# A change to a kernel

A Trainium2 kernel in Tile for eight cores. Each change is traced through the code before it is run; then its result is given, and at the end why.

## The inputs

From the reference program:

~~~python
kernel_name = 'mk_recurrent_d1_jaxref_r4_e8a0e9'
~~~

The reference program's inputs, by name, type and shape, before any split over the cores:

~~~text
L0_attn_x: bfloat16 [16, 512, 256]
L0_attn_w_in: bfloat16 [768, 256]
L0_attn_b_in: bfloat16 [768]
L0_attn_w_out: bfloat16 [256, 256]
L0_attn_b_out: bfloat16 [256]
L0_ffn_gate_w: bfloat16 [8, 256]
L0_ffn_w_gate: bfloat16 [8, 128, 256]
L0_ffn_w_up: bfloat16 [8, 128, 256]
L0_ffn_w_down: bfloat16 [8, 256, 128]
~~~

## The kernel

This version passes the check below.

~~~python
from concourse import mybir, masks, bass
from concourse.libnrt import get_dma_mask_from_physical, logical_to_physical_core_id, PhysicalAddress
CORE = ("core_a", "core_b", "hbm")
BF = mybir.dt.bfloat16
F32 = mybir.dt.float32
ALU = mybir.AluOpType
ACT = mybir.ActivationFunctionType
AX = mybir.AxisListType
SYNC = mybir.DependencyInfo(mybir.DependencyClass.Sync, mybir.DependencyReason.DATA)
FULL = 128 * 128
NT = 15
def input_shard_spec():
    return {"L0_attn_x": (CORE, None, None), "L0_ffn_w_gate": (CORE, None, None),
            "L0_ffn_w_up": (CORE, None, None), "L0_ffn_w_down": (CORE, None, None)}
def kernel(tc, ins, outs):
    nc = tc.nc
    x, out = ins["L0_attn_x"], outs[0]
    xv = x.rearrange("b (t p) d -> p (b t) d", p=128)
    ov = out.rearrange("(r b) (t p) d -> p r (b t) d", p=128, b=2)
    from contextlib import ExitStack
    with ExitStack() as es:
        const = es.enter_context(tc.sbuf_pool(name="const", bufs=1))
        work = es.enter_context(tc.sbuf_pool(name="work", bufs=2))
        ppool = es.enter_context(tc.sbuf_pool(name="pp", bufs=4))
        psA = es.enter_context(tc.psum_pool(name="psA", bufs=2))
        psB = es.enter_context(tc.psum_pool(name="psB", bufs=2))
        psM = es.enter_context(tc.psum_pool(name="psM", bufs=2))
        xs = const.tile([128, 8, 256], BF, name="xs")
        win_n = const.tile([128, 6, 256], BF, name="win_n")
        wiv = ins["L0_attn_w_in"].rearrange("(e p) d -> p e d", p=128)
        gw_n = const.tile([8, 256], BF, name="gw_n")
        we_n = const.tile([128, 6, 128], BF, name="we_n")
        wout_n = const.tile([128, 2, 256], BF, name="wout_n")
        bq_n = const.tile([128, 2], BF, name="bq_n")
        bv_n = const.tile([128, 2], BF, name="bv_n")
        bo_n = const.tile([1, 256], BF, name="bo_n")
        nc.sync.dma_start(out=xs[:, 0:2, :], in_=xv[:, 0:2, :])
        nc.scalar.dma_start(out=win_n[:, 0:4, :], in_=wiv[:, 0:4, :])
        nc.sync.dma_start(out=xs[:, 2:4, :], in_=xv[:, 2:4, :])
        nc.scalar.dma_start(out=bq_n[:], in_=ins["L0_attn_b_in"][0:256].rearrange("(e p) -> p e", p=128))
        nc.sync.dma_start(out=xs[:, 4:8, :], in_=xv[:, 4:8, :])
        nc.scalar.dma_start(out=gw_n[:], in_=ins["L0_ffn_gate_w"][:, :])
        nc.sync.dma_start(out=we_n[:, 0:2, :], in_=ins["L0_ffn_w_gate"].rearrange("o i (k d) -> i (o k) d", k=2))
        nc.scalar.dma_start(out=we_n[:, 2:4, :], in_=ins["L0_ffn_w_up"].rearrange("o i (k d) -> i (o k) d", k=2))
        nc.sync.dma_start(out=we_n[:, 4:6, :], in_=ins["L0_ffn_w_down"].rearrange("o (k p) i -> p (o k) i", p=128))
        nc.sync.dma_start(out=win_n[:, 4:6, :], in_=wiv[:, 4:6, :])
        nc.sync.dma_start(out=wout_n[:], in_=ins["L0_attn_w_out"].rearrange("(e p) d -> p e d", p=128))
        nc.sync.dma_start(out=bv_n[:], in_=ins["L0_attn_b_in"][512:768].rearrange("(e p) -> p e", p=128))
        nc.sync.dma_start(out=bo_n[:], in_=ins["L0_attn_b_out"].rearrange("(o d) -> o d", o=1))
        E = mybir.EngineType
        ms = es.enter_context(ExitStack())
        acts = ExitStack()
        acts.enter_context(tc.manual_schedule(engines={E.Activation}))
        hs = ExitStack()
        hs.enter_context(tc.manual_schedule(engines={E.DVE, E.Pool}))
        ident = const.tile([128, 128], BF, name="ident")
        masks.make_identity(nc, ident[:])
        shift = const.tile([128, 1], F32, name="shift")
        nc.vector.memset(shift[:], -64.0)
        mh = const.tile([128, 8], F32, name="mh")
        nc.vector.memset(mh[:], -0.5)
        ones = const.tile([128, 128], BF, name="ones")
        nc.vector.memset(ones[:], 1.0)
        mV = const.tile([128, 4], F32, name="mV")
        it = const.tile([128, 8], F32, name="it")
        nc.gpsimd.iota(it[:], [[1, 8]], base=-8, channel_multiplier=0, allow_small_or_imprecise_dtypes=True)
        pidx = const.tile([128, 1], mybir.dt.int32, name="pidx")
        nc.gpsimd.iota(pidx[:], [[0, 1]], base=0, channel_multiplier=1)
        hidx = const.tile([128, 1], mybir.dt.int32, name="hidx")
        nc.vector.tensor_scalar(hidx[:], pidx[:], 4, 3, ALU.logical_shift_right, ALU.bitwise_and)
        hf = const.tile([128, 1], F32, name="hf")
        nc.vector.tensor_copy(hf[:], hidx[:])
        for v in range(4):
            nc.vector.tensor_scalar(mV[:, v:v + 1], hf[:], float(v), None, ALU.is_equal)
        keep = const.tile([128, 2, 128], BF, name="keep")
        nc.gpsimd.affine_select(keep[:, 0, :], ones[:], pattern=[[1, 128]], compare_op=ALU.is_ge, fill=0.0, base=0, channel_multiplier=-1)
        nc.gpsimd.affine_select(keep[:, 1, :], ones[:], pattern=[[-1, 128]], compare_op=ALU.is_ge, fill=0.0, base=0, channel_multiplier=1)
        utri = const.tile([128, 128], BF, name="utri")
        nc.gpsimd.affine_select(utri[:], ones[:], pattern=[[1, 128]], compare_op=ALU.is_gt, fill=0.0, base=0, channel_multiplier=-1)
        k128 = const.tile([128, 8], F32, name="k128")
        nc.gpsimd.iota(k128[:], [[128, 8]], base=0, channel_multiplier=0, allow_small_or_imprecise_dtypes=True)
        jidx = const.tile([128, NT], F32, name="jidx")
        nc.gpsimd.iota(jidx[:], [[1, NT]], base=0, channel_multiplier=0, allow_small_or_imprecise_dtypes=True)
        ltri = const.tile([128, 8, 8], F32, name="ltri")
        nc.gpsimd.memset(ltri[:], 1.0)
        nc.gpsimd.affine_select(ltri[:], ltri[:], pattern=[[1, 8], [-1, 8]], compare_op=ALU.is_gt, fill=0.0, base=0, channel_multiplier=0)
        xd = nc.dram_tensor("xd", [NT * 128, 256], BF)
        yd = nc.dram_tensor("yd", [NT * 128, 256], BF)
        zt = const.tile([128, 256], BF, name="zt")
        nc.gpsimd.memset(zt[:], 0.0)
        def zero_xd():
            nc.gpsimd.dma_start(out=xd.rearrange("(j p) d -> p j d", p=128), in_=zt[:].unsqueeze(1).to_broadcast([128, NT, 256]))
        front = [0]
        def wtile(shape, dt):
            front[0] += 1
            if front[0] % 2 and ("moe" not in stored or "moe_done" in stored):
                return psM.tile(shape, dt, tag="w", name="wm")
            return psB.tile(shape, dt, tag="w", name="wb")
        stored = {}
        deferred = []
        def defer(f):
            if slots[0]:
                deferred.append(f)
            else:
                f()
        slots = [False]
        def evac(dst, src):
            nc.vector.tensor_copy(dst, src)
        stats = const.tile([128, 8, 6], F32, name="stats")
        mv = const.tile([128, 8, 2], F32, name="mv")
        rstd = const.tile([128, 8], F32, name="rstd")
        ve = const.tile([128, 8], F32, name="ve")
        xn = const.tile([128, 8, 256], BF, name="xn")
        xT = const.tile([128, 2, 8, 128], BF, name="xT")
        xnT = const.tile([128, 2, 8, 128], BF, name="xnT")
        def tposes(dst, src, p, copy):
            ps = wtile([128, 2, 2, 128], BF)
            for j in range(2):
                for dk in range(2):
                    nc.tensor.transpose(ps[:, dk, j, :], src[:, 2 * p + j, dk * 128:(dk + 1) * 128], ident[:])
            if copy is evac:
                evac(dst[:, :, 2 * p:2 * p + 2, :], ps[:])
            else:
                defer(lambda: copy(dst[:, :, 2 * p:2 * p + 2, :], ps[:]))
        def bn(p):
            for t in range(2 * p, 2 * p + 2):
                nc.vector.bn_stats(stats[:, t, :], xs[:, t, :])
        def agg(p):
            ts = slice(2 * p, 2 * p + 2)
            for t in range(2 * p, 2 * p + 2):
                nc.vector.bn_aggr(mv[:, t, :], stats[:, t, :])
            nc.vector.tensor_scalar(ve[:, ts], mv[:, ts, 1], 1e-5, None, ALU.add)
            nc.gpsimd.tensor_tensor(rstd[:, ts], ve[:, ts], mh[:, ts], ALU.pow)
        normed = set()
        def normalise(p):
            if p in normed:
                return
            normed.add(p)
            for t in range(2 * p, 2 * p + 2):
                nc.vector.tensor_scalar(xn[:, t, :], xs[:, t, :], mv[:, t, 0:1], rstd[:, t:t + 1], ALU.subtract, ALU.mult)
        def norm(p):
            normalise(p)
            tposes(xnT, xn, p, nc.scalar.copy if p < 2 else evac)
        def norm_w(t):
            if t in (4, 6):
                normalise(t // 2)
            xweight(t)
        winT = const.tile([128, 2, 6, 128], BF, name="winT")
        woT = const.tile([128, 2, 2, 128], BF, name="woT")
        bq = const.tile([128, 2], F32, name="bq")
        qT = const.tile([128, 2, 1024], BF, name="qT")
        kX = const.tile([128, 4, 2, 1024], BF, name="kX")
        v1 = const.tile([128, 8, 16, 17], BF, name="v1")
        co = const.tile([128, 256], BF, name="co")
        def win_qk():
            ps = wtile([128, 2, 4, 128], BF)
            for e in (0, 2, 1, 3):
                for dk in range(2):
                    nc.tensor.transpose(ps[:, dk, e, :], win_n[:, e, dk * 128:(dk + 1) * 128], ident[:])
            nc.scalar.copy(winT[:, :, 0:4, :], ps[:])
        def win_vo():
            ps = wtile([128, 2, 4, 128], BF)
            for e in range(2):
                for dk in range(2):
                    nc.tensor.transpose(ps[:, dk, e, :], win_n[:, 4 + e, dk * 128:(dk + 1) * 128], ident[:])
                    nc.tensor.transpose(ps[:, dk, 2 + e, :], wout_n[:, e, dk * 128:(dk + 1) * 128], ident[:])
            evac(winT[:, :, 4:6, :], ps[:, :, 0:2, :])
            evac(woT[:], ps[:, :, 2:4, :])
        kfull = const.tile([128, 2, 1024], BF, name="kfull")
        def kproj(p, et):
            sl = slice(256 * p, 256 * p + 256)
            ps = wtile([128, 256], F32)
            for dk in range(2):
                nc.tensor.matmul(ps[:], winT[:, dk, 2 + et, :], xnT[:, dk, 2 * p:2 * p + 2, :], start=dk == 0, stop=dk == 1)
            def out(copy):
                copy(kfull[:, et, sl], ps[:])
                for v in range(4):
                    nc.vector.tensor_scalar(kX[:, v, et, sl], kfull[:, et, sl], mV[:, v:v + 1], None, ALU.mult)
            if p < 2:
                defer(lambda: out(nc.scalar.copy))
            else:
                out(nc.vector.tensor_copy)
        def qproj(p, et):
            sl = slice(256 * p, 256 * p + 256)
            pq = wtile([128, 256], F32)
            for dk in range(2):
                nc.tensor.matmul(pq[:], winT[:, dk, et, :], xnT[:, dk, 2 * p:2 * p + 2, :], start=dk == 0, stop=dk == 1)
            if p < 2:
                defer(lambda: nc.scalar.activation(qT[:, et, sl], pq[:], ACT.Identity, bias=bq[:, et:et + 1]))
            else:
                nc.vector.tensor_scalar(qT[:, et, sl], pq[:], bq[:, et:et + 1], None, ALU.add)
        def qk(p, et):
            kproj(p, et)
            qproj(p, et)
        def vproj(p):
            t = 2 * p
            ps = wtile([128, 2, 256], F32)
            for j in range(2):
                for dk in range(2):
                    nc.tensor.matmul(ps[:, j, :], xnT[:, dk, t + j, :], winT[:, dk, 4:6, :], start=dk == 0, stop=dk == 1)
            src = ps[:].rearrange("p j (h c) -> p j h c", c=16)
            evac(v1[:, t:t + 2, :, 0:16], src)
        def co_row():
            ps = wtile([1, 256], F32)
            for dk in range(2):
                nc.tensor.matmul(ps[:], bv_n[:, dk:dk + 1], woT[:, dk, :, :], start=dk == 0, stop=False)
            nc.tensor.matmul(ps[:], ones[0:1, 0:1], bo_n[:], start=False, stop=True)
            nc.vector.tensor_copy(co[0:1, :], ps[:])
        xw = const.tile([128, 8, 256], BF, name="xw")
        rw = const.tile([128, 8], F32, name="rw")
        slot = const.tile([128, 8], mybir.dt.uint32, name="slot")
        eid = const.tile([128, NT], mybir.dt.int32, name="eid")
        R8 = [128, 8, 8]
        gwT = const.tile([128, 2, 8], BF, name="gwT")
        def gw_t():
            psg = wtile([128, 2, 8], BF)
            for dk in range(2):
                nc.tensor.transpose(psg[:, dk, :], gw_n[:, dk * 128:(dk + 1) * 128], ident[0:8, 0:8])
            evac(gwT[:], psg[:])
        def routing():
            lg = wtile([128, 9, 8], F32)
            for t in range(8):
                for dk in range(2):
                    nc.tensor.matmul(lg[:, t, :], xT[:, dk, t, :], gwT[:, dk, :], start=dk == 0, stop=dk == 1)
            for dk in range(2):
                nc.tensor.matmul(lg[:, 8, :], ones[:], gwT[:, dk, :], start=dk == 0, stop=dk == 1)
            G = const.tile([128, 8], F32, name="G")
            nc.vector.tensor_copy(G[:], lg[:, 8, :])
            yield 0
            with tc.high_priority():
                L = const.tile(R8, F32, name="L")
                nc.vector.tensor_tensor(L[:], G[:].unsqueeze(1).to_broadcast(R8), mv[:, :, 0:1].to_broadcast(R8), ALU.mult)
                nc.vector.tensor_tensor(L[:], lg[:, 0:8, :], L[:], ALU.subtract)
                top = const.tile([128, 8], F32, name="top")
                nc.vector.tensor_reduce(top[:], L[:], AX.X, ALU.max)
                eq = const.tile(R8, F32, name="eq")
                nc.vector.tensor_tensor(eq[:], L[:], top[:].unsqueeze(2).to_broadcast(R8), ALU.is_equal)
                nc.vector.tensor_tensor(eq[:], eq[:], it[:].unsqueeze(1).to_broadcast(R8), ALU.mult)
                first = const.tile([128, 8], F32, name="first")
                nc.vector.tensor_reduce(first[:], eq[:], AX.X, ALU.min)
                oh = const.tile(R8, BF, name="oh")
                nc.vector.tensor_tensor(oh[:], it[:].unsqueeze(1).to_broadcast(R8), first[:].unsqueeze(2).to_broadcast(R8), ALU.is_equal)
                rk = wtile([128, 9, 8], F32)
                nc.tensor.matmul(rk[:, 0:8, :], utri[:], oh[:], start=True, stop=False, skip_group_check=True)
                for t in range(8):
                    if t == 0:
                        nc.tensor.matmul(rk[:, 8, :], ones[:], oh[:, 0, :], start=False, stop=False, skip_group_check=True)
                        nc.tensor.matmul(rk[:, 1:8, :], ones[:], oh[:, 0:1, :].to_broadcast([128, 7, 8]), start=False, stop=False, skip_group_check=True)
                    else:
                        nc.tensor.matmul(rk[:, t + 1:9, :], ones[:], oh[:, t:t + 1, :].to_broadcast([128, 8 - t, 8]), start=False, stop=t == 7, skip_group_check=True)
                z = const.tile([128, 8], F32, name="z")
                nc.vector.tensor_tensor(z[:], top[:], rstd[:], ALU.mult)
                tot = const.tile([128, 8], F32, name="tot")
                nc.vector.tensor_copy(tot[:], rk[:, 8, :])
                tmp = const.tile(R8, F32, name="tmp")
                nc.vector.tensor_tensor(tmp[:], tot[:].unsqueeze(2).to_broadcast(R8), k128[:].unsqueeze(1).to_broadcast(R8), ALU.is_gt)
                ce = const.tile([128, 8], F32, name="ce")
                nc.vector.tensor_reduce(ce[:], tmp[:], AX.X, ALU.add)
                nc.vector.tensor_tensor(tmp[:], ltri[:], ce[:].unsqueeze(1).to_broadcast(R8), ALU.mult)
                be = const.tile([128, 8], F32, name="be")
                nc.vector.tensor_reduce(be[:], tmp[:], AX.X, ALU.add)
                b128 = const.tile([128, 8], F32, name="b128")
                nc.vector.tensor_scalar(b128[:], be[:], 128.0, None, ALU.mult)
                tmp2 = const.tile(R8, F32, name="tmp2")
                nc.vector.tensor_tensor(tmp2[:], rk[:, 0:8, :], b128[:].unsqueeze(1).to_broadcast(R8), ALU.add)
                nc.vector.tensor_tensor(tmp2[:], tmp2[:], oh[:], ALU.mult)
                sf = const.tile([128, 8], F32, name="sf")
                nc.vector.tensor_reduce(sf[:], tmp2[:], AX.X, ALU.add)
                nc.vector.tensor_copy(slot[:], sf[:])
                nc.vector.tensor_tensor(be[:], be[:], ce[:], ALU.add)
                R15 = [128, NT, 8]
                tmp3 = const.tile(R15, F32, name="tmp3")
                nc.vector.tensor_tensor(tmp3[:], jidx[:].unsqueeze(2).to_broadcast(R15), be[:].unsqueeze(1).to_broadcast(R15), ALU.is_ge)
                ef = const.tile([128, NT], F32, name="ef")
                nc.vector.tensor_reduce(ef[:], tmp3[:], AX.X, ALU.add)
                nc.vector.tensor_scalar(eid[:], ef[:], 7.0, None, ALU.min)
            yield 3
            nc.scalar.activation(rw[:], z[:], ACT.Tanh, scale=0.5)
            nc.vector.tensor_scalar(rw[:], rw[:], 0.5, 0.5, ALU.mult, ALU.add)
        scat = []
        def xweight(t):
            nc.vector.tensor_scalar(xw[:, t, :], xn[:, t, :], rw[:, t:t + 1], None, ALU.mult)
        def scatter(t):
            i = nc.gpsimd.indirect_dma_start(out=xd[:, :], out_offset=bass.IndirectOffsetOnAxis(ap=slot[:, t:t + 1], axis=0), in_=xw[:, t, :], in_offset=None)
            for p in scat:
                tc.declare_no_dep(i.ins, p.ins.name, reason="slots are unique")
            scat.append(i)
        wmine = const.tile([128, 768], BF, name="wmine")
        wall = const.tile([128, 8, 768], BF, name="wall")
        def wexp():
            ps = wtile([128, 6, 128], BF)
            for i in range(6):
                nc.tensor.transpose(ps[:, i, :], we_n[:, i, :], ident[:])
            def share():
                evac(wmine[:].rearrange("p (i c) -> p i c", c=128), ps[:])
                with tc.collective(replica_groups=[list(range(8))], shared_outs=[wall[:]], sems=1) as cc:
                    cc.remote_dma_broadcast_einops(wall[:], wmine[:], remote_sem=cc.sems[0], repeat="R p f -> S p R f")
                    cc.wait_inc(cc.sems[0], 16, acquire=[wall[:]])
            share()
        xsrt = const.tile([128, NT, 256], BF, name="xsrt")
        ysil = const.tile([128, NT, 256], BF, name="ysil")
        gt = const.tile([128, 8, 256], BF, name="gt")
        groups = [(0, 4), (4, 8), (8, 12), (12, 15)]
        regs = {}
        def moe_load():
            for g0, g1 in groups:
                ld = nc.sync.dma_start(out=xsrt[:, g0:g1, :], in_=xd[g0 * 128:g1 * 128, :].rearrange("(j p) d -> p j d", p=128))
                for p in scat:
                    tc.add_manual_dep(ld.ins, p.ins.name, SYNC, reason="sorted rows")
            _, vals = nc.values_load_multi_w_load_instructions(eid[0:1, 0:NT], engines=[mybir.EngineType.PE], min_val=0, max_val=7,
                                                               skip_runtime_bounds_check_because="clamped to 0..7 above")
            for j in range(NT):
                regs[j] = vals[j]
        pairs = [(j, min(j + 2, NT)) for j in range(0, NT, 2)]
        live = {}
        def moe_t(p):
            g0, g1 = pairs[p]
            n = g1 - g0
            ps = psB.tile([128, 2, 2, 128], BF, tag="w", name="wt")
            for j in range(n):
                for dk in range(2):
                    nc.tensor.transpose(ps[:, dk, j, :], xsrt[:, g0 + j, dk * 128:(dk + 1) * 128], ident[:])
            xsT = live[p, "x"] = work.tile([128, 2, 2, 128], BF, tag="xsT", name="xsT")
            evac(xsT[:, :, 0:n, :], ps[:, :, 0:n, :])
        def moe_gu(p):
            g0, g1 = pairs[p]
            gu = live[p, "gu"] = psM.tile([128, 2, 2, 128], F32, tag="w", name="gu")
            xsT = live.pop((p, "x"))
            for j in range(g1 - g0):
                for i in range(2):
                    for dk in range(2):
                        o = 256 * i + 128 * dk
                        nc.tensor.matmul(gu[:, i, j, :], wall[:, bass.ds(regs[g0 + j], 1), o:o + 128], xsT[:, dk, j, :], start=dk == 0, stop=dk == 1)
        def moe_h(p):
            g0, g1 = pairs[p]
            n = g1 - g0
            gu = live.pop((p, "gu"))
            th = work.tile([128, 2, 128], F32, tag="th")
            nc.scalar.activation(th[:, 0:n, :], gu[:, 0, 0:n, :], ACT.Tanh, scale=0.5)
            hh = live[p, "h"] = work.tile([128, 2, 128], BF, tag="hh", bufs=3, name="hh")
            nc.vector.scalar_tensor_tensor(th[:, 0:n, :], th[:, 0:n, :], 1.0, gu[:, 0, 0:n, :], ALU.add, ALU.mult)
            nc.vector.tensor_tensor(hh[:, 0:n, :], th[:, 0:n, :], gu[:, 1, 0:n, :], ALU.mult)
        def moe_y(p):
            g0, g1 = pairs[p]
            hh = live.pop((p, "h"))
            yp = live[p, "y"] = psM.tile([128, 2, 256], F32, tag="w", name="yp")
            for j in range(g1 - g0):
                nc.tensor.matmul(yp[:, j, :], hh[:, j, :], wall[:, bass.ds(regs[g0 + j], 1), 512:768], start=True, stop=True)
        def moe_s(p):
            g0, g1 = pairs[p]
            n = g1 - g0
            yp = live.pop((p, "y"))
            ty = work.tile([128, 2, 256], F32, tag="ty")
            nc.scalar.activation(ty[:, 0:n, :], yp[:, 0:n, :], ACT.Tanh, scale=0.25)
            nc.vector.scalar_tensor_tensor(ysil[:, g0:g1, :], ty[:, 0:n, :], 1.0, yp[:, 0:n, :], ALU.add, ALU.mult)
            if p % 2:
                g0 -= 2
                nc.sync.dma_start(out=yd[g0 * 128:g1 * 128, :].rearrange("(j p) d -> p j d", p=128), in_=ysil[:, g0:g1, :])
        def moe_pipe():
            n = len(pairs)
            for k in range(2 * n + 5):
                for f, at in ((moe_s, 6), (moe_h, 3), (moe_y, 5), (moe_gu, 2), (moe_t, 0)):
                    if k >= at and (k - at) % 2 == 0 and (k - at) // 2 < n:
                        f((k - at) // 2)
                yield
        def gather(t):
            nc.gpsimd.indirect_dma_start(out=gt[:, t, :], out_offset=None, in_=yd[:, :], in_offset=bass.IndirectOffsetOnAxis(ap=slot[:, t:t + 1], axis=0))
        NCH = 8
        mine = const.tile([128, NCH, 256], BF, name="mine")
        recv = [const.tile([128, 8, 1, 256], BF, name=f"recv{i}") for i in range(NCH)]
        P = {}
        ops = [(b, kt, et, v) for b in range(2) for kt in range(4) for et in range(2) for v in range(4)]
        PS = {}
        def span(kt):
            return max(kt - 1, 0), min(kt + 2, 4)
        def score(i):
            b, kt, et, v = ops[i]
            g0, g1 = span(kt)
            n = (g1 - g0) * 128
            ps = PS[i] = psA.tile([128, 2, 512], F32, tag="s", name="s")
            for j in range(2):
                r = 64 * j
                nc.tensor.matmul(ps[:, j, 0:n], kX[r:r + 64, v, et, b * 512 + kt * 128:b * 512 + kt * 128 + 128],
                                 qT[r:r + 64, et, b * 512 + g0 * 128:b * 512 + g1 * 128], start=True, stop=True)
        def expo(i, on_dve):
            b, kt, et, v = ops[i]
            g0, g1 = span(kt)
            n = (g1 - g0) * 128
            if (b, kt) not in P:
                P[(b, kt)] = ppool.tile([128, 16, 384], BF, tag="P", name="P")
            Pt = P[(b, kt)]
            h0 = et * 8 + v
            off = (g0 - (kt - 1)) * 128
            nc.scalar.activation(Pt[:, h0:h0 + 5:4, off:off + n], PS.pop(i)[:, :, 0:n], ACT.Exp, bias=shift[:, 0:1], scale=0.25)
            if (b, kt, et) == (1, 3, 1):
                blk = Pt[:, h0:h0 + 5:4, 0:128]
                nc.vector.tensor_tensor(blk, blk, keep[:, 0:1, :].to_broadcast([128, 2, 128]), ALU.mult)
            elif v == 3:
                hs = slice(et * 8, et * 8 + 8)
                for side in range(2):
                    if kt == 3 * side:
                        continue
                    blk = Pt[:, hs, 256 * side:256 * side + 128]
                    if on_dve:
                        nc.vector.tensor_tensor(blk, blk, keep[:, side:side + 1, :].to_broadcast([128, 8, 128]), ALU.mult)
                    else:
                        sg = 2 * side - 1
                        nc.gpsimd.affine_select(blk, blk, pattern=[[0, 8], [-sg, 128]], compare_op=ALU.is_ge, fill=0.0, base=0, channel_multiplier=sg)
        sbuf_s = const.tile([128, 8, 256], F32, name="sbuf_s")
        ctxs = {}
        rds = const.tile([128, 8, 16], F32, name="rds")
        flags = const.tile([128, 8], F32, name="flags")
        def check_rows(cc):
            cl = work.tile([128, 8, 16], F32, tag="sg", name="cl")
            nc.vector.tensor_scalar(cl[:], rds[:], 1e-33, 1e31, ALU.max, ALU.min)
            nc.vector.tensor_tensor(cl[:], cl[:], rds[:], ALU.is_equal)
            cb = const.tile([128, 1], BF, name="cb")
            with nc.allow_low_precision(reason="counts up to 128"):
                nc.vector.tensor_reduce(cb[:], cl[:], AX.XY, ALU.add)
            pf = psB.tile([128, 1], F32, tag="w", name="pf")
            nc.tensor.matmul(pf[:], ones[:], cb[:], start=True, stop=True)
            fm = const.tile([128, 1], F32, name="fm")
            nc.vector.tensor_copy(fm[:], pf[:])
            cc.remote_dma_broadcast_einops(flags[:], fm[:], remote_sem=cc.sems[NCH], repeat="R p f -> S p (R f)")
            cc.wait_inc(cc.sems[NCH], 16, acquire=[flags[:]])
        def fallback():
            st = ppool.tile([128, 16, 384], BF, tag="P", name="st")
            kf, qf, vf, mf, xf = st[:, 0:8, :], st[:, 8, 0:256], st[:, 9:12, 0:272], st[:, 12, :], st[:, 13, 0:256]
            fb = ppool.tile([128, 16, 384], BF, tag="P", name="fb")
            mk = fb[:, 14:16, :].rearrange("p a b -> p (a b)")
            nc.vector.memset(mk[:, 128:512], 0.0)
            nc.vector.memset(mk[:, 0:128], -1e30)
            nc.vector.memset(mk[:, 512:640], -1e30)
            for d in (1, 3):
                sg = 2 - d
                nc.gpsimd.affine_select(mk[:, 128 * d:128 * d + 128], mk[:, 128 * d:128 * d + 128], pattern=[[sg, 128]],
                                        compare_op=ALU.is_ge, fill=-1e30, base=0, channel_multiplier=-sg)
            with tc.For_i(0, 2) as b, tc.For_i(0, 2) as half:
                for j2 in range(2):
                    tq = b * 4 + half * 2 + j2
                    k0 = b * 512 + half * 128
                    nc.vector.tensor_copy(qf.rearrange("p (e q) -> p e q", e=2), qT[:, :, bass.ds(b * 512 + half * 256 + j2 * 128, 128)])
                    nc.vector.tensor_copy(kf.rearrange("p (v e) k -> p v e k", e=2), kX[:, :, :, bass.ds(k0, 384)])
                    nc.vector.tensor_copy(vf, v1[:, bass.ds(b * 4 + half, 3), :, :].rearrange("p t h c -> p t (h c)"))
                    nc.vector.tensor_copy(mf, mk[:, bass.ds((2 - j2) * 128 - half * 128, 384)])
                    nc.vector.tensor_copy(xf.unsqueeze(1), xn[:, bass.ds(tq, 1), :])
                    cp = psM.tile([128, 16, 17], F32, tag="w", name="fcp")
                    for g in range(8):
                        et, v = g // 4, g % 4
                        ps = psA.tile([128, 2, 512], F32, tag="s", name="fs")
                        for j in range(2):
                            r = 64 * j
                            nc.tensor.matmul(ps[:, j, 0:384], qf[r:r + 64, et * 128:et * 128 + 128], kf[r:r + 64, 2 * v + et, :], start=True, stop=False)
                        for j in range(2):
                            nc.tensor.matmul(ps[:, j, 0:384], ident[:], mf, start=False, stop=True)
                        mx = work.tile([128, 2], F32, tag="rd", name="mx")
                        nc.vector.tensor_reduce(mx[:], ps[:, :, 0:384], AX.X, ALU.max)
                        nc.vector.tensor_scalar(mx[:], mx[:], -0.25, None, ALU.mult)
                        pq = fb[:, 4 * (g % 2):4 * (g % 2) + 2, :]
                        for j in range(2):
                            nc.scalar.activation(pq[:, j, :], ps[:, j, 0:384], ACT.Exp, bias=mx[:, j:j + 1], scale=0.25)
                        pt = psB.tile([128, 2, 3, 128], BF, tag="w", name="fpt")
                        pk = fb[:, 4 * (g % 2) + 2:4 * (g % 2) + 4, :]
                        for j in range(2):
                            for k in range(3):
                                nc.tensor.transpose(pt[:, j, k, :], pq[:, j, k * 128:(k + 1) * 128], ident[:])
                        nc.vector.tensor_copy(pk, pt[:].rearrange("p j k c -> p j (k c)"))
                        for j in range(2):
                            h = et * 8 + v + 4 * j
                            for k in range(3):
                                nc.tensor.matmul(cp[:, h, :], pk[:, j, k * 128:(k + 1) * 128], vf[:, k, 17 * h:17 * h + 17], start=k == 0, stop=k == 2)
                    rd = work.tile([128, 16], F32, tag="fr", name="fr")
                    nc.vector.reciprocal(rd[:], cp[:, :, 16])
                    ctx = work.tile([128, 16, 16], BF, tag="ctx", name="ctx")
                    nc.vector.tensor_tensor(ctx[:], cp[:, :, 0:16], rd[:].unsqueeze(2).to_broadcast([128, 16, 16]), ALU.mult)
                    cf = ctx[:].rearrange("p a b -> p (a b)")
                    pc = psB.tile([128, 2, 128], BF, tag="w", name="fpc")
                    for dk in range(2):
                        nc.tensor.transpose(pc[:, dk, :], cf[:, dk * 128:(dk + 1) * 128], ident[:])
                    cT = work.tile([128, 2, 128], BF, tag="cT")
                    nc.vector.tensor_copy(cT[:], pc[:])
                    po = psB.tile([128, 256], F32, tag="w", name="fpo")
                    nc.tensor.matmul(po[:], ident[:], xf, start=True, stop=False)
                    nc.tensor.matmul(po[:], ones[:], co[:], start=False, stop=False)
                    for dk in range(2):
                        nc.tensor.matmul(po[:], cT[:, dk, :], woT[:, dk, :, :], start=False, stop=dk == 1)
                    sg = work.tile([128, 1, 256], F32, tag="sg", name="fsg")
                    nc.vector.scalar_tensor_tensor(sg[:], po[:].unsqueeze(1), 0.25, gt[:, bass.ds(tq, 1), :], ALU.mult, ALU.mult)
                    nc.vector.tensor_tensor(mine[:, bass.ds(tq, 1), :], sg[:], xs[:, bass.ds(tq, 1), :], ALU.add)
            with tc.collective(replica_groups=[list(range(8))], shared_outs=[r[:] for r in recv], sems=NCH) as cc:
                for t in range(8):
                    send(cc, t)
        def weigh(t, cp):
            rd = rds[:, t, :]
            nc.vector.reciprocal(rd, cp[:, :, 16])
            ctx = ctxs[t] = work.tile([128, 16, 16], BF, tag="ctx", name="ctx")
            nc.vector.tensor_tensor(ctx[:], cp[:, :, 0:16], rd.unsqueeze(2).to_broadcast([128, 16, 16]), ALU.mult)
        def pv(t, cp, heads):
            b, qt = t // 4, t % 4
            kts = [k for k in (qt - 1, qt, qt + 1) if 0 <= k < 4]
            for h in heads:
                for k in kts:
                    o = (qt - (k - 1)) * 128
                    nc.tensor.matmul(cp[:, h, :], P[(b, k)][:, h, o:o + 128], v1[:, b * 4 + k, h, :], start=k == kts[0], stop=k == kts[-1])
        def finish_a(t):
            cp = wtile([128, 16, 17], F32)
            pv(t, cp, range(8))
            yield 0
            pv(t, cp, range(8, 16))
            weigh(t, cp)
            yield 1
        def out_bias(t, po):
            nc.tensor.matmul(po[:], ident[:], xn[:, t, :], start=True, stop=False)
            nc.tensor.matmul(po[:], ones[:], co[:], start=False, stop=False)
        def finish_b(t, po=None):
            cf = ctxs[t][:].rearrange("p a b -> p (a b)")
            ps = wtile([128, 2, 128], BF)
            for dk in range(2):
                nc.tensor.transpose(ps[:, dk, :], cf[:, dk * 128:(dk + 1) * 128], ident[:])
            cT = work.tile([128, 2, 128], BF, tag="cT")
            nc.vector.tensor_copy(cT[:], ps[:])
            yield 1
            if po is None:
                po = wtile([128, 256], F32)
                out_bias(t, po)
            for dk in range(2):
                nc.tensor.matmul(po[:], cT[:, dk, :], woT[:, dk, :, :], start=False, stop=dk == 1)
            if t < SPLIT and not (t in gathered and now[0] >= gathered[t] + 3):
                nc.vector.tensor_copy(sbuf_s[:, t, :], po[:])
                stored[t] = 1
            else:
                combine(t, po[:])
            yield
        done = {}
        gathered = {}
        def send(cc, i):
            (nc.scalar if i >= 6 else nc.sync).dma_start(out=ov[:, 0, i, :], in_=mine[:, i, :])
            for arm in tc.SwitchCoreId([mybir.EngineType.Pool, mybir.EngineType.SP]):
                rank = arm.logical % 8
                base = arm.logical - rank
                phys = [logical_to_physical_core_id(base + r, arm.node_id_4, trn_type="TRN2") for r in range(8)]
                if rank == 0:
                    cc.wait_entry_barrier(synchronizes=[recv[i][:]])
                    inc = sum(bin(get_dma_mask_from_physical(phys[r], phys[0])).count("1") for r in range(1, 8))
                    cc.wait_inc(cc.sems[i], inc, acquire=[recv[i][:]])
                    nc.sync.dma_start(out=ov[:, 1:8, i, :], in_=recv[i][:, 1:8, 0, :])
                else:
                    pa = PhysicalAddress.from_phys(phys[0], node_id=arm.node_id_4)
                    cc.remote_dma(recv[i][:, rank, :, :], mine[:, i:i + 1, :], remote_sem=cc.sems[i], pid=pa.pnc,
                                  routing_id=pa.rid, dma_engine_mask=get_dma_mask_from_physical(phys[rank], phys[0]))
        def combine(t, src):
            sg = work.tile([128, 256], F32, tag="sg")
            nc.vector.scalar_tensor_tensor(sg[:], src, 0.25, gt[:, t, :], ALU.mult, ALU.mult)
            nc.vector.tensor_tensor(mine[:, t, :], sg[:], xs[:, t, :], ALU.add)
            done[t] = now[0]
        SPLIT = 6
        now = [0]
        def one(cost, f, *a):
            f(*a)
            yield cost
        def both(t):
            yield from finish_a(t)
            yield from finish_b(t)
        with ms:
            r = routing()
            bn(0)
            agg(0)
            win_qk()
            bn(1)
            tposes(xT, xs, 0, nc.scalar.copy)
            norm(0)
            agg(1)
            tposes(xT, xs, 1, nc.scalar.copy)
            nc.gpsimd.tensor_copy(bq[:], bq_n[:])
            zero_xd()
            bn(2)
            agg(2)
            bn(3)
            agg(3)
            qk(0, 0)
            gw_t()
            normalise(1)
            tposes(xT, xs, 2, nc.scalar.copy)
            tposes(xT, xs, 3, nc.scalar.copy)
            nc.gpsimd.memset(v1[:, :, :, 16:17], 1.0)
            nc.gpsimd.memset(co[:], 0.0)
            score(0)
            score(1)
            next(r)
            hs.close()
            acts.close()
            def route():
                yield from r
            state = dict(routed=None, loaded=None, moe=None)
            sent = []
            def route_then_note():
                yield from route()
                state["routed"] = now[0]
            def moe_all():
                stored["moe"] = 1
                yield from moe_pipe()
                state["moe"] = now[0]
                stored["moe_done"] = 1
            def piece(f, *a):
                f(*a)
                yield 0
            def pieces(*fs):
                for f in fs:
                    f[0](*f[1:])
                    yield 0
            bg = [(0, route_then_note()), (0, pieces((kproj, 0, 1), (qproj, 0, 1), (norm, 1), (kproj, 1, 0), (qproj, 1, 0), (kproj, 1, 1), (qproj, 1, 1), (wexp,), (win_vo,), (vproj, 0), (vproj, 1), (co_row,), (norm, 2), (norm, 3), (kproj, 2, 0), (qproj, 2, 0), (qproj, 3, 0)))]
            bg += [(18, both(0)), (0, pieces((kproj, 2, 1), (qproj, 2, 1), (qproj, 3, 1), (kproj, 3, 0), (kproj, 3, 1))),
                   (26, both(1)), (0, pieces((vproj, 2), (vproj, 3))), (34, both(2)), (34, both(3)), (50, both(4)), (57, both(5))]
            moe_q = [(0, moe_all())]
            class Chains:
                def __init__(self, queue, width):
                    self.queue, self.width, self.active = queue, width, []
                def step(self, i):
                    while True:
                        while len(self.active) < self.width and self.queue and self.queue[0][0] <= i:
                            self.active.append([i, self.queue.pop(0)[1]])
                        for c in self.active:
                            if c[0] <= i:
                                break
                        else:
                            return False
                        self.active.remove(c)
                        self.active.append(c)
                        try:
                            c[0] = i + 1 + (next(c[1]) or 0)
                            return True
                        except StopIteration:
                            self.active.remove(c)
                def left(self):
                    return bool(self.queue or self.active)
            bgs, moes = Chains(bg, 2), Chains(moe_q, 1)
            cc = None
            slots[0] = True
            for i in range(64):
                now[0] = i
                expo(i, (state["routed"] is not None and state["loaded"] is None) or (state["moe"] is not None and i < state["moe"] + 14) or i >= 56)
                for f in deferred:
                    f()
                deferred.clear()
                if i + 2 < 64:
                    score(i + 2)
                if state["routed"] is not None and i > state["routed"] and len(scat) < 8:
                    norm_w(len(scat))
                    scatter(len(scat))
                    if len(scat) == 8:
                        moe_load()
                        state["loaded"] = i
                elif state["moe"] is not None and i > state["moe"] and len(gathered) < 8:
                    t = len(gathered)
                    gather(t)
                    gathered[t] = i
                if state["loaded"] is not None and i >= state["loaded"] + 8:
                    moes.step(i)
                bgs.step(i)
                if i < 8:
                    bgs.step(i)
                for t in range(SPLIT):
                    if t in stored and t not in done and t in gathered and i >= gathered[t] + 5:
                        combine(t, sbuf_s[:, t, :])
                        break
                if i == 61:
                    cps = {t: wtile([128, 16, 17], F32) for t in (7, 6)}
                    pv(7, cps[7], range(8))
                if i == 62:
                    pv(6, cps[6], range(8))
                if cc is None and state["loaded"] is not None:
                    cc = ms.enter_context(tc.collective(replica_groups=[list(range(8))], shared_outs=[r[:] for r in recv] + [flags[:]], sems=NCH + 1))
                for t in range(8):
                    if t in done and t not in sent and i >= done[t] + 4:
                        send(cc, t)
                        sent.append(t)
                        break
            i = 64
            while moes.left():
                moes.step(i)
                i += 1
            for t in range(len(gathered), 8):
                gather(t)
            while bgs.left():
                bgs.step(i)
                i += 1
            for t in range(SPLIT):
                if t not in done:
                    combine(t, sbuf_s[:, t, :])
            for t in range(6):
                if t not in sent:
                    send(cc, t)
            last = (8, 12, 9, 13, 10, 14, 11, 15)
            fin = {}
            for t in (7, 6):
                pv(t, cps[t], last)
                po = wtile([128, 256], F32)
                out_bias(t, po)
                fin[t] = finish_b(t, po=po)
                weigh(t, cps[t])
                for _ in fin[t]:
                    pass
            send(cc, 7)
            check_rows(cc)
            send(cc, 6)
        low = const.tile([1, 1], F32, name="low")
        nc.vector.tensor_reduce(low[:], flags[0:1, :], AX.X, ALU.min)
        good = const.tile([1, 1], mybir.dt.int32, name="good")
        nc.vector.tensor_copy(good[:], low[:])
        count = nc.values_load(good[0:1, 0:1], min_val=0, max_val=128 * 128, skip_runtime_bounds_check_because="a count of 128 x 128 rows")
        with tc.If(count < FULL):
            fallback()
~~~

## The check

Each version is built for the chip and then run in the instruction-level simulator with its race detector on. The run must end, and the outputs must be finite and agree with the reference within bounds. A version can fail by a data race, a semaphore race, a deadlock, NaN or inf, wrong values, a read of memory that it has not written, or a refusal by the build. The simulator fills memory that was never written with NaN and refuses most reads of bytes that still belong to an earlier tile. Tile gives a tile its slot at its first write; tiles of one tag take their slots in the order in which the code first writes them, while other ready work may be reordered; a deadlock over slots is found when the kernel is built.

## Change 1, to the kernel above

~~~diff
--- before.py
+++ after.py
@@ -417,6 +417,7 @@
             cb = const.tile([128, 1], BF, name="cb")
             with nc.allow_low_precision(reason="counts up to 128"):
                 nc.vector.tensor_reduce(cb[:], cl[:], AX.XY, ALU.add)
+            yield
             pf = psB.tile([128, 1], F32, tag="w", name="pf")
             nc.tensor.matmul(pf[:], ones[:], cb[:], start=True, stop=True)
             fm = const.tile([128, 1], F32, name="fm")
@@ -691,22 +692,30 @@
                 if t not in sent:
                     send(cc, t)
             last = (8, 12, 9, 13, 10, 14, 11, 15)
-            fin = {}
-            for t in (7, 6):
-                pv(t, cps[t], last)
-                po = wtile([128, 256], F32)
-                out_bias(t, po)
-                fin[t] = finish_b(t, po=po)
-                weigh(t, cps[t])
-                for _ in fin[t]:
+            with tc.manual_schedule(engines={E.DVE, E.PE}):
+                pt = psA.tile([128, 2, 512], F32, tag="s", name="po")
+                po = {t: pt[:, 7 - t, 0:256] for t in (7, 6)}
+                fin = {t: finish_b(t, po=po[t]) for t in (7, 6)}
+                chk = check_rows(cc)
+                pv(7, cps[7], last)
+                weigh(7, cps[7])
+                out_bias(7, po[7])
+                pv(6, cps[6], last)
+                next(fin[7])
+                weigh(6, cps[6])
+                out_bias(6, po[6])
+                next(fin[7])
+                send(cc, 7)
+                next(fin[6])
+                next(chk)
+                next(fin[6])
+                for _ in chk:
                     pass
-            send(cc, 7)
-            check_rows(cc)
-            send(cc, 6)
+                send(cc, 6)
         low = const.tile([1, 1], F32, name="low")
         nc.vector.tensor_reduce(low[:], flags[0:1, :], AX.X, ALU.min)
         good = const.tile([1, 1], mybir.dt.int32, name="good")
         nc.vector.tensor_copy(good[:], low[:])
         count = nc.values_load(good[0:1, 0:1], min_val=0, max_val=128 * 128, skip_runtime_bounds_check_because="a count of 128 x 128 rows")
-        with tc.If(count < FULL):
+        with tc.If(count < FULL, preferred_fallthrough_block=False):
             fallback()
~~~

### Trace

**Step 1. The diff by hunk.**
- `check_rows` gains a bare `yield` between the `tensor_reduce` into `cb` and the `pf` tile, so it becomes a generator. It touches `rds`, `cl` (tag "sg"), `cb`, `pf` (psB tag "w"), `fm`, `flags` and `cc.sems[NCH]`.
- The tail loop over t = 7, 6 becomes a block under `tc.manual_schedule(engines={E.DVE, E.PE})`, with steps interleaved by hand.
- The two `po` tiles move from `wtile` to one psA tile, tag "s", `[128, 2, 512]` F32. `po[7]` is `pt[:, 0, 0:256]` and `po[6]` is `pt[:, 1, 0:256]`.
- `send(cc, 7)`, the check and `send(cc, 6)` move inside the block.
- `tc.If` gains `preferred_fallthrough_block=False`.

**Step 2. Do the generators run to the end of their useful work?** `chk = check_rows(cc)` runs nothing. `next(chk)` emits the two `cl` operations and the reduce. `for _ in chk: pass` emits the `pf` matmul, `fm`, the broadcast and the wait, then ends. The `allow_low_precision` block closes before the `yield`. For `fin[7]`, the first `next` emits transposes and the `cT` copy and stops at `yield 1`. The second skips `if po is None`, emits two matmuls, takes `combine` because 7 < SPLIT is false, and stops at the last `yield`. Nothing follows that yield, so an unfinished generator loses no instruction. `fin[6]` likewise gets two calls.

**Step 3. Data before each read.** `finish_b` evaluates `ctxs[t]` only at its first `next`. `weigh(7, …)` precedes the first `next(fin[7])`, and `weigh(6, …)` precedes `next(fin[6])`. `out_bias(7)` and `out_bias(6)` each precede their own second `next`, so each `start=True` comes before the `start=False` matmuls. Could `rds` be partly unwritten at `next(chk)`? Rows 0..5 come from the drained chains, rows 7 and 6 from the two `weigh` calls, all earlier. All 16 heads of `cps[t]` exist: heads 0..7 at i = 61 and 62, heads 8..15 from `last`.

**Step 4. The psA tile.** Banks: psA 2 × 2, psB 2 × 1 and psM 2 × 1 make 8, unchanged. The new tile is the 65th of tag "s", with the same shape as `score`'s tiles. Its slot comes from a score tile read by `expo` at i = 62 or 63, and those Exps wait for nothing in the tail. Each half is 512 fp32, 2 KiB, one bank; 256 columns fit. The Trainium skill's PSUM page says `first_mm` clears only the bank holding the output, so `out_bias(6)` in bank 1 leaves the bits of `po[7]` in bank 0 alone. Do PE and DVE meet in a bank? `combine(7)` reads bank 0 while PE may write bank 1; different banks are clean by the same page. Accesses within a bank are ordered by true dependencies: `combine` follows its matmuls. `po[:]` on a sliced view is ordinary slicing, as with `mk` and `qf`.

**Step 5. Does the fixed order on two engines close a cycle?**
PE: pv7, bias7, pv6, transposes7, bias6, matmuls7, transposes6, matmuls6, pf.
DVE: weigh7, cT7, weigh6, combine7, cT6, cl and cb, combine6, fm.
weigh7 needs pv7. transposes7 need weigh7. cT7 needs transposes7. weigh6 needs pv6, which PE has before transposes7. matmuls7 need cT7; combine7 needs matmuls7. transposes6 need weigh6, earlier on DVE. cT6 needs transposes6; matmuls6 need cT6; pf needs cb, before combine6; fm needs pf. Every edge goes forward in one merged order, so data edges alone make no cycle.

**Step 6. Slot edges are the real danger.** `cps[6]` is released by weigh6, which DVE runs after cT7. Can the `ps` of `finish_b(7)` need that slot? By the printed timing, the last `both(5)` runs about i = 57..62, and the MoE appears to end before 61. `wtile` then alternates pools, so `cps[7]` and `cps[6]` take counts k and k+1, one per pool. If po of t = 5 takes k+2 at i = 62, ps7 is k+3, in the pool of `cps[6]`. That pool has two slots; the other last held ps of t = 5, freed by an earlier `cT` copy. ps7 enters without weigh6.
ps6 is k+4, in the pool of `cps[7]`: the holders are `cps[7]`, freed by weigh7, and po of t = 5, freed by an earlier DVE read. `pf` is in psB, whichever pool that is; its holders are a cps tile, ps7 or ps6, all released by weigh or `cT` copies before fm on DVE.
With the other parity, ps7 falls beside `cps[7]`, already released by weigh7. If the MoE were still running at 61, both cps tiles would hold psB and the later bg work could land there; exact step counts are not fully formed here, but `on_dve` and the gather conditions suggest an earlier end.

**Step 7. SBUF rings.** Tag "ctx", 2 slots: 4, 5, 7, 6 in some order of first writes. ctx6 needs at worst a context read by transposes of t = 4 or 5, before the block. Tag "cT": cT6 needs cT5 or earlier, whose readers precede. Tag "sg": combine7, `cl`, combine6. combine6's third entry needs combine7's `sg`, finished earlier on DVE; `cl` needs an older combine. No release lies later on the same engine than the taker.

**Step 8. Does a blocked DVE hold up something it waits for?** combine7 reads `gt[:, 7, :]` from a gather issued before the tail. That gather reads `yd` and `slot`, written by earlier MoE and routing work. `combine` for t < 6 also precedes. None needs the tail.

**Step 9. Cross-core order.** The emission order stays send 7, flags broadcast and wait, send 6. Each core's broadcast precedes its send 6, and `flags` needs `fm`, which needs no message. Semaphores stay at one per send plus `cc.sems[NCH]`, so no wait gains another increment. The `SwitchCoreId` arms name Pool and SP, neither in the manual set.

**Step 10. The last hunk.** `fallback` takes tag "s" tiles after `pt` has been read by both combines. `preferred_fallthrough_block` selects block layout by its name; whether `tc.If` accepts it is not in the printed lines, and the condition is unaltered.

**Step 11. Weighing.** No data, semaphore or slot edge fails in the traced order. The riskiest new point is ps7 entering before `weigh(6, …)`, with both engines in fixed order; it closes on `bufs=2` for psM and psB, with `weigh(7, cps[7])` placed before the first `next(fin[7])`. The residual risk is the unseen keyword and the nesting of `manual_schedule` inside the open collective. The forecast is a pass.

Verdict before the run: it passes the check (chance of passing: 83 in 100).

### Result

The version passed the check.

## Why change 1 passed

A near version deadlocked:

~~~text
concourse.bass_interp.DeadlockException: Deadlock detected!
Tile wb_5418 (needed by I-5419, InstMatmult from kernel.py::520) is waiting for a slot of tag 'w' of pool 'psB' (bufs=2); all of that tag's slots are held by wb_4674, wb_5371.
If the tiles on a line above must be live at the same time, raise bufs= for their tag or give some of them another tag.
Core 0, ins I-5420, InstMatmult from kernel.py::520 deadlocked waiting for instruction I-5419, InstMatmult from kernel.py::520 to start in instruction I-5420
Core 0, ins I-5422, InstTensorCopy from kernel.py::522 deadlocked waiting for instruction I-5420, InstMatmult from kernel.py::520 to complete in instruction I-5422
[cut]
~~~

From that version to this one:

~~~diff
--- before.py
+++ after.py
@@ -694,5 +694,6 @@
             last = (8, 12, 9, 13, 10, 14, 11, 15)
             with tc.manual_schedule(engines={E.DVE, E.PE}):
-                po = {t: wtile([128, 256], F32) for t in (7, 6)}
+                pt = psA.tile([128, 2, 512], F32, tag="s", name="po")
+                po = {t: pt[:, 7 - t, 0:256] for t in (7, 6)}
                 fin = {t: finish_b(t, po=po[t]) for t in (7, 6)}
                 chk = check_rows(cc)
~~~

The tightest point is the first transpose tile of `finish_b(7)`. DVE is in manual order and runs `weigh(7, cps[7])`, then the `cT` copy, and only then `weigh(6, cps[6])`. So `cps[6]` stays held until that `cT` copy is done, while the copy needs the transposes, which need a slot of tag "w".

The near version made both `po` tiles with `wtile`, and `out_bias(7, po[7])` comes before the transposes. Its message fits this: `wb_5418`, needed by I-5419, waits for psB, and I-5422, an InstTensorCopy, waits for I-5420. The two InstMatmult and the copy match the transposes and `cT` of `finish_b`. The holders `wb_4674` and `wb_5371` are likely `cps[6]` and `po[7]`; the message does not name the tiles. `cps[6]` would be freed by a DVE instruction behind I-5422, and `po[7]` by `combine`, which needs `cT`. Neither can go first.

Here `pt = psA.tile([128, 2, 512], F32, tag="s", name="po")` takes both `po` out of "w". Removing two `wtile` calls leaves the alternation as it was, so the tile still falls in psB, now beside `cps[6]` alone. `pt` reuses a slot that only the last Exps must free. The deciding rule, a slot held until its last reader runs, comes from the message and the fixed order in the code.

On a chip. No chip run of this version is shown, and a pass in the simulator leaves that open.

The trace in hindsight. Step 6 decided it: it put the first transpose tile in the pool of `cps[6]` and found the other slot free. Its tile count rested on a guess about when `both(5)` and the MoE end; the near message agrees with that placement. Step 11 is incomplete where it says the risk "closes on `bufs=2` for psM and psB, with `weigh(7, cps[7])` placed before the first `next(fin[7])`": the near version has both and deadlocked. Those two do not suffice; here `po` also lies outside tag "w", in psA tag "s". Step 10 left open whether `tc.If` takes `preferred_fallthrough_block`, and step 11 the nested `manual_schedule`; the pass settles that both build.

To carry over. When a change fixes the order of two engines and several tiles share a tag, list at each first write the holders of the slots and check that at least one slot is free or has a holder whose last reader is not queued behind the new tile's own reader. Count alternating allocators such as `wtile` call by call.
